# A change to a kernel

A Trainium2 kernel in raw Bass. Each change is traced through the code before it is run; then its result is given, and at the end why.

## The inputs

From the reference program:

~~~python
kernel_name = 'mk_gps_d1_gnn_r8_09e7db'
~~~

The reference program's inputs, by name, type and shape:

~~~text
x: float32 [6250, 512]
src: int32 [100000]
dst: int32 [100000]
L0_gnn_W_src: float32 [512, 512]
L0_gnn_b_src: float32 [512]
L0_gnn_W_dst: float32 [512, 512]
L0_gnn_b_dst: float32 [512]
L0_gnn_W_val: float32 [512, 512]
L0_gnn_b_val: float32 [512]
L0_gnn_attn_l: float32 [8, 64]
L0_gnn_attn_r: float32 [8, 64]
L0_mix_Wq: float32 [512, 512]
L0_mix_Wk: float32 [512, 512]
L0_mix_Wv: float32 [512, 512]
L0_mix_Wo: float32 [512, 512]
L0_mix_omega_q: float32 [64, 64]
L0_mix_omega_k: float32 [64, 64]
L0_ffn_gate_w: float32 [1, 512, 8]
L0_ffn_experts: float32 [8, 512, 512]
~~~

## The kernel

This version passes the check below. Parts that the changes do not touch are left out, as marked.

~~~python
import concourse.bass as bass
from concourse import mybir
from contextlib import ExitStack
FP32 = mybir.dt.float32
INT32 = mybir.dt.int32
BF16 = mybir.dt.bfloat16
ALU = mybir.AluOpType
ACT = mybir.ActivationFunctionType
AX = mybir.AxisListType
N, D = 6250, 512
E = 100000
H, F = 8, 64
P = 125
T = N // P
ET = E // P
KC = D // 128
GT = 2 * P
G = N // GT
C = H // 2
NCH = 16
CL = E // NCH
CT = CL // P
X = 8
CAP = N // X
SLOT = 112
XT = 7
XR = SLOT * XT
# ... lines 28 to 33 stand in the diff
LOGLAG = 2
EARLY = 5
XW = D + 2
F1 = F + 1
DV = H * F1
NX = XT
AHEAD = 5
XA = X * XT
QN = 4
TS = 10
NOBODY = 1.0e6
TC = 8
TP = ET // TC
HALF = T // 2
TB = 4
NB = -(-CT // TB)
EPS_LN = 1e-5
EPS_PHI = 1e-8
FCLAMP = 50.0
FAR = -1.0e30
BITS = 30
SINK = 8
SCALE = F ** -0.5
def block_tiles(k):
    return NCH * (min(TB * k + TB, CT) - TB * k)
def logits_by(k):
    return sum(block_tiles(j) for j in range(k, NB, 2))
class Steps:
    def __init__(self, eng, sem, passed=None):
        self.passed = passed
        self.eng, self.sem, self.base, self.n, self.i, self.per = eng, sem, 0, 0, 0, 0
    def loop(self, i, per):
        if self.per == 0:
            self.base += self.n
        self.n, self.i, self.per = 0, i, per
    def end(self, trips):
        assert self.n == self.per, (self.n, self.per)
        self.base, self.n, self.i, self.per = self.base + trips * self.per, 0, 0, 0
    def done(self, ins, apart=False):
        self.n += 1
        ins.then_inc(self.sem, 1)
# ... lines 75 to 83 left out
        for n, f in stages:
            if n <= c < T + n:
                f(c - n)
    for c in range(LAG):
        step(c)
    if steps:
        steps.n -= per * LAG
    with eng.Fori(LAG, T) as c:
        if steps:
            steps.loop(c, per)
        for n, f in stages:
            f(c - n)
    if steps:
        steps.end(T)
    for c in range(T, T + LAG):
        step(c)
def rev(a):
    return a[:, ::-1]
def gps_layer(nc, x, srcT, dstT, dst, W_src, b_src, W_dst, b_dst, W_val, b_val, attn_l, attn_r,
              Wq, Wk, Wv, Wo, omega_q, omega_k, gate_w, experts, out):
    ctx = ExitStack()
    with ctx:
        def sb(name, shape, dt=FP32):
            return ctx.enter_context(nc.sbuf_tensor(name, shape, dt))
        def sem(name):
            return ctx.enter_context(nc.semaphore(name))
        def dram(name, shape):
            return nc.dram_tensor(name, shape, FP32, kind="Internal").ap()
        el_tab = dram("el_tab", (N, H))
        er_tab = dram("er_tab", (N, H))
        val_tab = dram("val_tab", (N, DV))
        xm_tab = dram("xm_tab", (N, D))
        er_starts = dram("er_starts", (E, H))
        R1 = sb("R1", [128, 26024])
        R2 = sb("R2", [128, 16384])
        xnT_all = R1[:, 0:KC * N].rearrange("p (k n) -> p k n", k=KC)
        scan_d = R1[:, 0:CL]
        scan_x = R1[:, CL:2 * CL]
        scan_m = R1[:, 2 * CL:3 * CL]
        scan_p = R1[:, 3 * CL:4 * CL + 1]
        acc = R1[0:P, 0:T * XW].rearrange("p (t n) -> p t n", t=T)
# ... lines 125 to 134 stand in the diff
        topf, top_hi, top_lo = [rcnt_[0:TP, TC * k:TC * k + TC] for k in (1, 2, 3)]
        p_starts, t_iota = R2[0:TP, 2500:2500 + P + 1], R2[0:TP, 2700:2700 + T]
        past = R2[0:TP, 0:TC * (P + 1)].rearrange("p (c q) -> p c q", c=TC)
        in_p = R2[0:TP, 1010:1010 + TC * P].rearrange("p (c q) -> p c q", c=TC)
        in_t = R2[0:TP, 2050:2050 + TC * T].rearrange("p (c q) -> p c q", c=TC)
        lt_sb = [R2[0:2 * H, 14592 + GT * s_:14592 + GT * s_ + GT] for s_ in range(2)]
        look = R2[0:P, 0:ET * H]
        exp_w = R2[:, 0:X * KC * D].rearrange("p (e k n) -> p e k n", e=X, k=KC)
        s_wsrc = R2[:, 6400:8448].rearrange("p (k n) -> p k n", k=KC)
        s_wdst = R2[:, 8448:10496].rearrange("p (k n) -> p k n", k=KC)
        s_prod = R2[:, 10496:12544].rearrange("p (k n) -> p k n", k=KC)
        s_al = R2[:, 12544:13056]
        s_ar = R2[:, 13056:13568]
        s_bs = R2[:, 13568:14080]
        s_bd = R2[:, 14080:14592]
        src_i = sb("src_i", [P, ET], INT32)
        dst_i = sb("dst_i", [P, ET], INT32)
        negdst = sb("negdst", [P, ET])
        elr_all = negdst[:, :].rearrange("p (a t h) -> p a t h", a=2, h=H)
        ident = sb("ident", [128, 128])
        ones = sb("ones", [128, 128])
        halves = sb("halves", [128, 128])
        before = sb("before", [128, 128])
        omk = sb("omk", [128, 128])
        omq = sb("omq", [128, 128])
        half2 = sb("half2", [128, 2])
        bval = R2[0:P, 15632:16144]
        welr = R2[:, 16144:16208].rearrange("p (k n) -> p k n", k=KC)
        belr = R2[0:P, 16208:16224]
        gw = sb("gw", [128, KC, X])
        eps = sb("eps", [128, 1])
# ... lines 166 to 172 stand in the diff
            _, v_ = nc.values_load_multi_w_load_instructions(pairs[0:1, bass.ds(c, 1), 0:2].rearrange("p a n -> p (a n)"), engines=(eng_type,),
                                                             min_val=0, max_val=ET // 2 - 1)
            return v_
        work = sb("work", [128, 6400])
        def wk(a, n):
            return work[:, a:a + n]
        x_in = [wk(1024 * b, 1024).rearrange("p (j n) -> p j n", j=2) for b in range(NXI)]
        ln_st6 = [wk(6144 + 12 * b, 12).rearrange("p (j n) -> p j n", j=2) for b in range(2)]
        ln_mv = [wk(6168 + 4 * b, 4).rearrange("p (j n) -> p j n", j=2) for b in range(2)]
        ln_std = [wk(6176 + 2 * b, 2) for b in range(2)]
        ln_rstd = [wk(6180 + 2 * b, 2) for b in range(2)]
        st6 = wk(4128, 12).rearrange("p (j n) -> p j n", j=2)
        mv = wk(4140, 4).rearrange("p (j n) -> p j n", j=2)
        xT = [wk(1000 * b, 1000).rearrange("p (k n) -> p k n", k=KC) for b in range(2)]
        ts = wk(2000, 1000)
        ts3 = ts.rearrange("p (k n) -> p k n", k=KC)
        ts2 = wk(3000, 1000)
        ts23 = ts2.rearrange("p (k n) -> p k n", k=KC)
        phi = wk(4000, 1024).rearrange("p (j n) -> p j n", j=2)
        vext = wk(5024, 1032).rearrange("p (j c n) -> p j c n", j=2, c=C)
        nk = wk(6056, 16).rearrange("p (j n) -> p j n", j=2)
        vout = R2[0:P, 14592:14592 + 2 * DV].rearrange("p (j n) -> p j n", j=2)
        vout4 = vout.rearrange("p j (h f) -> p j h f", h=H)
        xm = [wk(1024 * b, 1024).rearrange("p (j n) -> p j n", j=2) for b in range(2)]
        rq = wk(2048, 1000)
        attnT = [wk(3048 + 1000 * b, 1000).rearrange("p (k n) -> p k n", k=KC) for b in range(2)]
        targets = [work[0:P, 5048 + 512 * b:5560 + 512 * b].rearrange("p (g c h) -> p g c h", c=NCH, h=H) for b in range(2)]
        ends, chunk_of, spread = wk(3700, 4), wk(3704, NCH), wk(3720, 4 * NCH).rearrange("q (k c) -> q k c", k=NCH)
        candv, cfl, last_max, spare = wk(3784, 2 * NCH), wk(3816, 2), wk(3820, NB), wk(5500, TB * P)
        onehot = [wk(2112 + 128 * s, P) for s in range(2)]
        absd = [wk(2368 + 128 * s, P) for s in range(2)]
        iota_f = wk(2624, P)
        one125 = wk(2750, 1)
        zrow = wk(2752, D)
        thr = wk(3266, 1)
        cmp = wk(3272, ET // 2)
        cnt = wk(3674, 2)
        xmb = wk(0, 4 * D).rearrange("p (j n) -> p j n", j=4)
        xn2b = wk(5500, D)
        stds = wk(6024, 2)
        den = wk(4150, H)
        xT6 = wk(4200, 500)
        xT63 = xT6.rearrange("p (k n) -> p k n", k=KC)
        gK, gA, gB, sel, win, pre, cnt_t, keep = [work[0:P, a_:a_ + T * X]
                                                  for a_ in (5100, 2600, 2200, 3000, 3400, 4000, 4400, 5500)]
        gT, hits = wk(5900, 4 * P), wk(3000, 4 * P)
        found, trial, miss, trialw = wk(4800, 1), wk(4802, 1), wk(4804, 1), wk(4810, P)
        same = omk
        slot_s = sb("slot_s", [P, T], INT32)
        slot_g = sb("slot_g", [P, T], INT32)
        noff = sb("noff", [P, T])
        tb = [sb(f"tb{i}", [P, T]) for i in range(3)]
        sm = sb("sm", [P, 8, X])
        smi = sb("smi", [NCH, 1, 1], INT32)
        xsn = [work[0:SLOT, D * s:D * (s + 1)] for s in range(2)]
        xsT = [work[:, 1024 + 448 * s:1472 + 448 * s] for s in range(2)]
        xs = [R1[0:SLOT, D * q:D * (q + 1)] for q in range(NX)]
        ys = [R1[0:SLOT, D * (NX + q):D * (NX + q + 1)] for q in range(NX)]
        hot_b = R1[0:P, 8192:8192 + T * SLOT].rearrange("p (t b) -> p t b", t=T)
        hot_a = R1[0:P, 14000:14000 + T * QN * XA].rearrange("p (t q a) -> p t q a", t=T, q=QN)
        qty = work[0:P, 1920:1920 + T * QN].rearrange("p (t q) -> p t q", q=QN)
        xst = work[0:SLOT, 2200:2200 + QN * XA]
# ... lines 235 to 240 stand in the diff
            return ps[0:rows, b + k // 2, (k % 2) * GT + lo:(k % 2) * GT + lo + n]
        names = """elr_params omega_params xn_ready xnT_ready elr_ready idx_loaded val_params proj_params consts_ready
            row_ready er_zeroed er_ready heads_in el_written pe_passed lt_psum lt_copied ln_var ln_std elr_psum v_psum vg_read lq_psum wo_loaded er_started ert_loaded xm_ready wo_psum
            attn_ready sp_passed xm_back x1_ready x1_kept
            block_summed experts_loaded y_ready xs_normed xs_transposed
            pool_step pool_passed tops_loaded node_ready tops_below tops_psum looked_up_a looked_up_b starts_moved chunk_er iota_ready
            weights_kept tile_free vals_ready slots_ready hots_ready hots_psum onehot_free acc_free welr_ready
            xn_transposed fq_read kt_psum lq_read vg_psum v_copied fk_read fk_psum kt_copied qt_psum
            phi_ready kv_added kv_psum qt_copied fq_psum kvb_ready phiq_ready qkv_psum el_added spread_ready cand_psum fold_psum fold_kept targets_ready seg_t_psum negdst_ready
            f_psum cmp_ready hi_psum weights_ready weights_psum hi_ready msg_ready onehot_ready xT6_ready
            gate_read gate_psum xn2_ready xn2_transposed col_ready col_psum cnt_ready cnt_psum pre_ready
            pre_psum gA_ready gT_psum xsT_copied y_psum act_step var_ready std_ready kexp_done qexp_done dst_t_copied
            er_t_copied shifted dve_step dve_passed dve_misc""".split()
        S = {n: sem(n) for n in names}
        logits_in = [sem(f"logits_in{q}") for q in range(2)]
        x_loaded = [sem(f"x_loaded{b}") for b in range(NXI)]
        xT_loaded = [sem(f"xT_loaded{b}") for b in range(2)]
        val_written = [sem(f"val_written{j}") for j in range(2)]
        xm_in = [sem(f"xm_in{j}") for j in range(2)]
        xm_out = [sem(f"xm_out{j}") for j in range(2)]
        gathered = [sem(f"gathered{q}") for q in range(PAIRS)]
        xs_loaded = [sem(f"xs_loaded{q}") for q in range(NX)]
        out_written = [sem(f"out_written{q}") for q in range(NX)]
        def by_tile(tab):
            return tab.rearrange("(p t) n -> p t n", t=T)
        def tile_rows(tab, t):
            return by_tile(tab)[:, bass.ds(t, 1), :].rearrange("p a n -> p (a n)")
        def pair_rows(tab, g):
            return by_tile(tab)[:, bass.ds(2 * g, 2), :]
        def rows(tab, t):
            return tab[bass.ds(t * P, P), :]
        block = ctx.enter_context(nc.Block())
        @block.sync
        def _(sp_):
            eng = sp_
            wv4 = "(k p) n -> p k n"
            def load_x(g):
                if g >= NXI:
                    eng.wait_ge(S["xn_transposed"], g - NXI + 1)
                eng.dma_start(x_in[g % NXI][0:P, :, :], by_tile(x)[:, 2 * g:2 * g + 2, :]).then_inc(x_loaded[g % NXI], 16)
            el_v, er_v = by_tile(el_tab), by_tile(er_tab)
# ... lines 282 to 286 left out
            with nc.allow_non_contiguous_dma(reason="32-byte rows"):
# ... lines 288 to 304 left out
                eng.dma_start(er_starts.rearrange("(p a r) h -> p a (r h)", p=P, a=16),
                              blank.unsqueeze(1).to_broadcast([P, 16, 400])).then_inc(S["er_zeroed"], 16)
# ... lines 307 to 310 left out
            def load_xT(g, b, used):
                if used is not None:
                    eng.wait_ge(S["v_psum"], used)
                eng.dma_start(xT[b], xnT_all[:, :, bass.ds(g * GT, GT)]).then_inc(xT_loaded[b], 16)
# ... lines 315 to 339 left out
            eng.dma_start(R2[0:P, 8448:8448 + ET * H], er_starts.rearrange("(p r) h -> p (r h)", p=P)).then_inc(S["ert_loaded"], 16)
# ... lines 341 to 357 left out
            def load_xm(t):
                hold(S["xm_back"], 16 * t)
                eng.dma_start(xmb[0:P, bass.ds(t % 4, 1), :].rearrange("p a n -> p (a n)"), rows(xm_tab, t)).then_inc(S["xm_back"], 16)
            def store_x1(t):
                hold(S["x1_ready"], t + 1)
                hold(S["x1_kept"], 16 * t)
                eng.dma_start(rows(out, t), acc[:, bass.ds(t, 1), 0:D].rearrange("p a n -> p (a n)")).then_inc(S["x1_kept"], 16)
# ... lines 365 to 381 left out
        def _(eng):
# ... lines 383 to 407 left out
            for t in range(T):
                eng.indirect_dma_start(out=look[:, P * t:P * t + P].bitcast(INT32), out_offset=None, in_=dst.rearrange("(a b) -> a b", b=P),
                                       in_offset=bass.IndirectOffsetOnAxis(ap=slot_g[:, t:t + 1], axis=0))\
# ... lines 411 to 414 left out
            def gather_logits(k):
                if k + 2 < NB:
                    eng.wait_ge(logits_in[k % 2], 16 * logits_by(k + 2))
                for g in range(TB * k, min(TB * k + TB, CT)):
                    for c in range(NCH):
                        t = c * CT + g
                        eng.indirect_dma_start(out=ELP[:, g, c, :], out_offset=None, in_=el_tab[:, :],
                                               in_offset=bass.IndirectOffsetOnAxis(ap=src_i[:, t:t + 1], axis=0)).then_inc(logits_in[k % 2], 16)
            for k in range(NB - 1, NB - 1 - EARLY, -1):
                gather_logits(k)
            eng.wait_ge(S["heads_in"], 32)
            eng.indirect_dma_start(out=sm[0:NCH, 0, :], out_offset=None, in_=er_tab[:, :],
                                   in_offset=bass.IndirectOffsetOnAxis(ap=smi[0:NCH, 0, 0:1], axis=0)).then_inc(S["chunk_er"], 16)
# ... lines 428 to 430 left out
            for t in range(T):
                eng.indirect_dma_start(out=er_starts[:, :], out_offset=bass.IndirectOffsetOnAxis(ap=slot_s[:, t:t + 1], axis=0),
                                       in_=elr_all[:, 1, t, :], in_offset=None,
                                       bounds_check=E - 1, oob_is_err=False).then_inc(S["er_started"], 16)
            for k in range(NB - 1 - EARLY, -1, -1):
# ... lines 436 to 438 left out
            eng.wait_ge(S["er_t_copied"], NB)
# ... lines 440 to 449 left out
            def gather_pair(u):
                for s in range(2):
                    eng.indirect_dma_start(out=ring[:, (2 * u + s) % RING, :], out_offset=None, in_=val_tab[:, :],
                                           in_offset=bass.IndirectOffsetOnAxis(ap=src_i[:, 2 * u + s:2 * u + s + 1], axis=0))\
                        .then_inc(gathered[u % PAIRS], 16)
            def report(u):
                eng.wait_ge(gathered[u % PAIRS], 32 * (u // PAIRS + 1))
                eng.sem_inc(S["vals_ready"], 2)
            for u in range(ET // 2):
# ... lines 459 to 462 left out
            for u in range(ET // 2 - BEHIND, ET // 2):
# ... lines 464 to 466 left out
            def read_rows(n):
# ... lines 468 to 470 left out
                eng.indirect_dma_start(out=xs[q], out_offset=None, in_=out[:, :],
                                       in_offset=bass.IndirectOffsetOnAxis(ap=xs_tok[:, n:n + 1], axis=0),
# ... lines 473 to 475 left out
            for n in range(XA):
                q = n % NX
                eng.wait_ge(S["y_ready"], n + 1)
                eng.indirect_dma_start(out=out[:, :], out_offset=bass.IndirectOffsetOnAxis(ap=xs_tok[:, n:n + 1], axis=0),
# ... lines 480 to 484 left out
        def _(pe):
            pe.sem_inc(S["tile_free"], RING - 1)
# ... lines 487 to 505 left out
            def logits(g, s):
# ... lines 507 to 511 left out
                for k in range(KC):
                    last = mm(ps[0:2 * H, 4 + s, 0:GT], welr[:, k, :], xnT_all[:, k, bass.ds(g * GT, GT)], k == 0, k == KC - 1)
                last.then_inc(S["lt_psum"], 1)
            def turn_back(g, s):
# ... lines 516 to 521 left out
                for j in range(2):
                    last = pe.transpose(ps[0:P, 6 + s, 16 * j:16 * j + 16], lt_sb[s][:, j * P:j * P + P], ident[0:2 * H, 0:2 * H])
# ... lines 524 to 605 left out
            def sums_of_keys(g, b):
                if not isinstance(g, int) or g >= 2:
                    pe.wait_ge(S["attn_ready"], g - 1)
                for c in range(C):
                    last = mm(chunk(2 * b, c, 0, GT), kob[:, c, :], xnT_all[:, c, bass.ds(g * GT, GT)])
# ... lines 611 to 639 left out
            for k in range(NB):
# ... lines 641 to 648 left out
            mm(ps[0:T, 4, 0:ET // 2], ones[0:1, 0:T], negdst[0:1, :].rearrange("p (u s) -> p u s", s=2)[:, :, 0]).then_inc(S["f_psum"], 1)
            for k in range(NB - 1, -1, -1):
                if k < NB - 2:
                    pe.wait_ge(S["el_added"], NB - 2 - k)
                else:
                    pe.wait_ge(S["dst_t_copied"], NB)
                pe.wait_ge(logits_in[k % 2], 16 * logits_by(k))
                turn_block(ELP, k, k % 2)
            pe.wait_ge(S["er_t_copied"], NB)
# ... lines 658 to 661 left out
            for k in range(NB):
                pe.wait_ge(S["weights_ready"], k + 1)
                if k >= 2:
                    pe.wait_ge(S["weights_kept"], k - 1)
# ... lines 666 to 669 left out
            pe.wait_ge(S["weights_kept"], NB)
            zb16 = zrow.bitcast(BF16)
            def block_sums(c):
# ... lines 673 to 675 left out
                halves_of = [ps[0:P, bass.ds(2 * a + k, 1), 0:DV // 2].rearrange("p a n -> p (a n)") for k in range(2)]
                for o_ in halves_of:
                    mm(o_, zb16[0:1, 0:P], zb16[0:1, 0:DV // 2], True, False)
                def tiles(u, lastone):
                    for s in range(2):
# ... lines 681 to 683 left out
                        row = ring[:, bass.ds((2 * u + s) % RING, 1), :].rearrange("p a n -> p (a n)")
                        m = mm(halves_of[0], onehot[s][0:P, :], row[:, 0:DV // 2], False, stop)
                        if not lastone:
                            m.then_inc(S["tile_free"], 1)
                        mm(halves_of[1], onehot[s][0:P, :], row[:, DV // 2:DV], False, stop).then_inc(S["onehot_free"], 1)
# ... lines 689 to 737 left out
            def product(n, s, e_):
                pe.wait_ge(S["xsT_copied"], n + 1)
                pe.wait_ge(S["y_ready"], max(n - 1, 0) if isinstance(n, int) else n - 1)
                for k in range(KC):
                    last = mm(ps[0:SLOT, 6 + s, :], xsT[s][:, k * SLOT:k * SLOT + SLOT],
                              exp_w[:, bass.ds(e_, 1), k, :].rearrange("p a n -> p (a n)"), k == 0, k == KC - 1)
# ... lines 744 to 755 left out
        def _(act):
            st = Steps(act, S["act_step"])
            fn = act.activation
# ... lines 759 to 771 left out
            def deviation(g, s):
                act.wait_ge(S["ln_var"], g + 1)
                fn(ln_std[s][0:P, :], ln_mv[s][0:P, :, 1], ACT.Sqrt, bias=eps[0:P, :]).then_inc(S["ln_std"], 1)
            def copy_xT(g, s):
                act.wait_ge(S["xn_transposed"], g + 1)
                fn(xnT_all[:, :, bass.ds(g * GT, GT)].rearrange("p (b q) n -> p b q n", q=2),
                   two(2 * s).rearrange("p b (q n) -> p b q n", q=2), ACT.Copy).then_inc(S["xnT_ready"], 1)
            def copy_lt(g, s):
# ... lines 780 to 782 left out
                fn(lt_sb[s], ps[0:2 * H, 4 + s, 0:GT], ACT.Copy).then_inc(S["lt_copied"], 1)
            def copy_logits(g, s):
                act.wait_ge(S["elr_psum"], g + 1)
                fn(elr_all[:, :, bass.ds(2 * g, 2), :], ps[0:P, 6 + s, 0:32].rearrange("p (j a h) -> p a j h", j=2, a=2), ACT.Copy)\
# ... lines 787 to 806 left out
            def group(g):
                act.wait_ge(S["kt_psum"], g + 1)
                act.wait_ge(S["phiq_ready"], g)
                fn(ts, two(0), ACT.Copy, scale=SCALE).then_inc(S["kt_copied"], 1)
                fn(ts2, two(0), ACT.Square, scale=SCALE).then_inc(S["kt_copied"], 1)
                def v_copy(j):
                    act.wait_ge(S["v_psum"], 2 * g + j + 1)
                    act.wait_ge(S["kv_psum"], g)
                    fn(vext[0:P, j, :, 0:128], ps[0:P, 3, :].rearrange("p (c n) -> p c n", c=C), ACT.Copy).then_inc(S["v_copied"], 1)
                v_copy(0)
                for j in range(2):
                    act.wait_ge(S["fk_read"], 4 * g + 2 * j + 2)
                    fn(phi[0:P, j, :], phi[0:P, j, :], ACT.Exp).then_inc(S["kexp_done"], 1)
                    fn(nk[0:P, j, :], nk[0:P, j, :], ACT.Exp, scale=-0.5).then_inc(S["kexp_done"], 1)
                act.wait_ge(S["qt_psum"], g + 1)
                act.wait_ge(S["fk_psum"], 2 * g + 2)
                fn(ts, two(0), ACT.Copy, scale=SCALE).then_inc(S["qt_copied"], 1)
                fn(ts2, two(0), ACT.Square, scale=SCALE).then_inc(S["qt_copied"], 1)
                v_copy(1)
                act.wait_ge(S["fq_read"], g + 1)
                fn(ts, ts, ACT.Exp).then_inc(S["qexp_done"], 1)
                act.wait_ge(S["lq_read"], g + 1)
                fn(ts2, ts2, ACT.Exp, scale=-0.5).then_inc(S["qexp_done"], 1)
            def trip(g):
                group(g)
            trips(act, G, trip)
            act.wait_ge(S["fold_psum"], 1)
            fn(kvb, ps[:, 6, :].rearrange("p (c n) -> p c n", c=C), ACT.Copy).then_inc(S["fold_kept"], 1)
            act.wait_ge(S["fold_psum"], 2)
            fn(w_o, ps[:, 0:C, :], ACT.Copy).then_inc(S["fold_kept"], 1)
            by_block = negdst[:, :].rearrange("p (c g) -> p g c", g=CT)
            def spread_targets(k):
                n = min(TB, CT - TB * k)
                fn(targets[k % 2][:, 0:n, :, :], by_block[:, TB * k:TB * k + n, :].unsqueeze(3).to_broadcast([P, n, NCH, H]), ACT.Copy)\
                    .then_inc(S["targets_ready"], 1)
            act.wait_ge(S["negdst_ready"], 1)
            for k in range(2):
                spread_targets(k)
            def store_xm(g, b):
                act.wait_ge(S["xm_ready"], 2 * g + 2)
                act.dma_start(pair_rows(xm_tab, g), xm[b][0:P, :, :]).then_inc(xm_out[b], 16)
            def trip(i):
                store_xm(2 * i, 0)
                store_xm(2 * i + 1, 1)
            trips(act, G // 2, trip)
            store_xm(G - 1, 0)
            act.wait_ge(S["attn_ready"], G)
            m3 = scan_m.rearrange("q (p g) -> q g p", g=CT)
            for k in range(NB):
                act.wait_ge(S["seg_t_psum"], 2 * k + 1)
                if k + 2 < NB:
                    spread_targets(k + 2)
                act.wait_ge(S["seg_t_psum"], 2 * k + 2)
                n = min(TB, CT - TB * k)
                fn(m3[:, TB * k:TB * k + n, :], ps[:, 2 + k % 2, 0:n * P].rearrange("q (g p) -> q g p", g=n), ACT.Copy).then_inc(S["er_t_copied"], 1)
            ew_v = EW.rearrange("p (c g) h -> p g c h", c=NCH)
            def keep_weights(k):
                act.wait_ge(S["weights_psum"], k + 1)
                n = min(TB, CT - TB * k)
                fn(ew_v[:, TB * k:TB * k + n, :, :], ps[0:P, 6 + k % 2, 0:n * 128].rearrange("p (g c h) -> p g c h", g=n, c=NCH), ACT.Copy)                    .then_inc(S["weights_kept"], 1)
            for k in range(NB):
                act.wait_ge(S["shifted"], k + 1)
                x_ = scan_x[:, TB * k * P:min(TB * k * P + TB * P, CL)]
                fn(x_, x_, ACT.Exp).then_inc(S["weights_ready"], 1)
                if k >= 1:
                    keep_weights(k - 1)
            keep_weights(NB - 1)
            act.wait_ge(S["iota_ready"], 1)
            act.wait_ge(S["hi_ready"], 1)
            def onehots(u, c):
                for s in range(2):
                    k2 = 2 * (u + c) + s
                    fn(absd[s][0:P, :], iota_f[0:P, :], ACT.Abs, bias=negdst[:, bass.ds(2 * u + s, 1)]).then_inc(S["act_step"], 1)
                    act.wait_ge(S["act_step"], k2 + c + 1)
                    act.wait_ge(S["onehot_free"], k2 + 1)
                    fn(onehot[s][0:P, :], absd[s][0:P, :], ACT.Relu, scale=-1.0, bias=1.0).then_inc(S["onehot_ready"], 1)
            def copy_xn2(t):
                act.wait_ge(S["xn2_transposed"], t + 1)
                act.wait_ge(S["gate_psum"], t)
                fn(xT6, ps[:, 4, 0:500], ACT.Copy).then_inc(S["xT6_ready"], 1)
            def block_onehots(c):
                lo, hi = pairs_of(mybir.EngineType.Activation, c)
                with act.If(lo < hi):
                    with act.Fori(lo, hi) as u:
                        onehots(u + 1, c)
                if not isinstance(c, int) or c >= 4:
                    copy_xn2(c - 4)
                fn(iota_f[0:P, :], iota_f[0:P, :], ACT.Identity, bias=one125[0:P, :]).then_inc(S["act_step"], 1)
                act.wait_ge(S["act_step"], 2 * (hi + c) + 2 + c + 1)
                if not isinstance(c, int) or c < T - 1:
                    onehots(hi, c + 1)
                return hi
            def copy_sums(c, hi):
                act.wait_ge(S["onehot_free"], 2 * (hi + c) + 2 + 2)
                a = c % 2
                sums = ps[0:P, bass.ds(2 * a, 2), 0:DV // 2].rearrange("p k (h f) -> p k h f", f=F1)
                fn(acc[:, bass.ds(c, 1), 0:D].rearrange("p a (k h f) -> p (a k) h f", k=2, f=F), sums[:, :, :, 0:F], ACT.Copy)\
                    .then_inc(S["block_summed"], 1)
                fn(accd[:, bass.ds(c, 1), :].rearrange("p a (k h) -> p (a k) h", k=2), sums[:, :, :, F], ACT.Copy)\
                    .then_inc(S["acc_free"], 1)
            def deviation2(t):
                act.wait_ge(S["var_ready"], t + 1)
                fn(stds[0:P, bass.ds(t % 2, 1)], acc[:, bass.ds(t, 1), D + 1:D + 2].rearrange("p a n -> p (a n)"), ACT.Sqrt, bias=eps[0:P, :])\
                    .then_inc(S["std_ready"], 1)
            onehots(0, 0)
            def last_xn2(c):
                if isinstance(c, int) and c >= T - 4:
                    copy_xn2(c)
            staggered(act, ((0, lambda c: copy_sums(c, block_onehots(c))), (2, deviation2), (4, last_xn2)))
            def trip(i):
                for s in range(2):
                    n = 2 * i + s
                    act.wait_ge(S["xs_transposed"], n + 1)
                    act.wait_ge(S["y_psum"], max(n - 1, 0) if isinstance(n, int) else n - 1)
                    fn(xsT[s], ps[:, 4 + s, 0:KC * SLOT], ACT.Copy).then_inc(S["xsT_copied"], 1)
            trips(act, X * XT // 2, trip)
        @block.vector
        def _(v):
            st = Steps(v, S["dve_step"], S["dve_passed"])
            node, start, nxt, tmp = noff[:, :], tb[0][:, :], tb[1][:, :], tb[2][:, :]
            def first_tile():
                v.wait_ge(S["node_ready"], 1)
                v.wait_ge(S["tops_loaded"], 16)
                st.done(v.tensor_copy(topf, tops))
                st.done(v.tensor_tensor(out=past, in0=topf.unsqueeze(2).to_broadcast([TP, TC, P + 1]),
                                        in1=p_starts.unsqueeze(1).to_broadcast([TP, TC, P + 1]), op=ALU.is_lt))
                st.done(v.tensor_reduce(out=top_hi, in_=past[:, :, 1:P + 1], axis=AX.X, op=ALU.add))
                st.done(v.scalar_tensor_tensor(out=top_lo, in0=top_hi, scalar=float(T), in1=topf, op0=ALU.mult, op1=ALU.add))
                st.done(v.tensor_scalar(top_lo, top_lo, float(-N), None, ALU.add))
                st.done(v.tensor_tensor(out=in_p, in0=past[:, :, 1:P + 1], in1=past[:, :, 0:P], op=ALU.subtract))
                st.done(v.tensor_tensor(out=in_t, in0=top_lo.unsqueeze(2).to_broadcast([TP, TC, T]),
                                        in1=t_iota.unsqueeze(1).to_broadcast([TP, TC, T]), op=ALU.is_lt))
# ... lines 939 to 943 left out
            def first_edge(lo, hi, sem_):
# ... lines 945 to 948 left out
                st.done(v.tensor_tensor(out=l3, in0=i3, in1=node[:, lo:hi].unsqueeze(2).to_broadcast([P, n_, P]), op=ALU.is_lt))
# ... lines 950 to 979 left out
            def fold_logit_weights():
                v.wait_ge(S["elr_params"], 96)
                for w_, a_, o_ in ((s_wsrc, s_al, 0), (s_wdst, s_ar, H)):
                    st.done(v.tensor_tensor(out=s_prod, in0=w_, in1=a_.unsqueeze(1).to_broadcast([128, KC, D]), op=ALU.mult))
                    st.done(v.tensor_reduce(out=welr[:, :, o_:o_ + H], in_=s_prod.rearrange("p k (h f) -> p k h f", h=H), axis=AX.X, op=ALU.add))
                for b_, a_, o_ in ((s_bs, s_al, 0), (s_bd, s_ar, H)):
                    st.done(v.tensor_tensor(out=b_, in0=b_, in1=a_, op=ALU.mult))
                    st.done(v.tensor_reduce(out=belr[:, o_:o_ + H], in_=b_[0:P, :].rearrange("p (h f) -> p h f", h=H), axis=AX.X, op=ALU.add))
                st.done(v.tensor_tensor(out=belr[:, 0:H], in0=belr[:, 0:H], in1=belr[:, H:2 * H], op=ALU.add))
                v.sem_inc(S["welr_ready"], 1)
            def add_bias():
                v.wait_ge(S["elr_ready"], G)
                er_ = elr_all[:, 1, :, :]
                v.tensor_tensor(out=er_, in0=er_, in1=belr[:, 0:H].unsqueeze(1).to_broadcast([P, T, H]), op=ALU.add).then_inc(S["er_ready"], 1)
# ... lines 994 to 1019 left out
            st.done(v.memset(vout4[:, :, :, F:F1], 1.0))
            v.wait_ge(S["val_params"], 32)
            v.wait_ge(S["consts_ready"], 2)
            def trip(g):
                st.loop(g, 3)
                def values(j):
                    v.wait_ge(S["vg_psum"], 2 * g + j + 1)
                    v.wait_ge(val_written[j], 16 * g)
                    v.tensor_tensor(out=vout4[:, j, :, 0:F], in0=ps[0:P, 2, :].rearrange("p (h f) -> p h f", h=H),
                                    in1=bval.rearrange("p (h f) -> p h f", h=H), op=ALU.add).then_inc(S["vg_read"], 1)
                values(0)
                for j in range(2):
# ... lines 1032 to 1034 left out
                    v.tensor_scalar(nk[0:P, j, :], ps[0:P, 7, 0:H], EPS_PHI * EPS_PHI, None, ALU.max).then_inc(S["fk_read"], 1)
                for j in range(2):
                    v.wait_ge(S["kexp_done"], 4 * g + 2 * j + 2)
                    st.done(v.tensor_scalar(nk[0:P, j, :], nk[0:P, j, :], EPS_PHI, None, ALU.max))
                    p3 = phi[0:P, j, :].rearrange("p (h m) -> p h m", h=H)
                    v.tensor_tensor(out=p3, in0=p3, in1=nk[0:P, j, :].unsqueeze(2).to_broadcast([P, H, F]), op=ALU.mult)\
# ... lines 1041 to 1051 left out
                v.tensor_tensor(out=xnT_all[:, :, bass.ds(g * GT, GT)], in0=ts3, in1=ts23, op=ALU.mult).then_inc(S["phiq_ready"], 1)
# ... lines 1053 to 1056 left out
            for r in range(2):
                h_ = slice(F * r, F * r + F)
                for c in range(C):
                    v.tensor_copy(kob[h_, c, h_], kv4[h_, c, 128:129].to_broadcast([F, F])).then_inc(S["dve_misc"], 1)
# ... lines 1061 to 1066 left out
            def divide(g, b):
# ... lines 1068 to 1073 left out
                v.tensor_tensor(out=attnT[b], in0=xnT_all[:, :, bass.ds(g * GT, GT)], in1=rq.rearrange("p (k n) -> p k n", k=KC), op=ALU.mult)\
# ... lines 1075 to 1098 left out
            for k in range(NB):
# ... lines 1100 to 1108 left out
            v.wait_ge(S["er_t_copied"], NB)
# ... lines 1110 to 1114 left out
            def columns(k):
                return TB * k * P, min(TB * k * P + TB * P, CL)
            for i, k in enumerate(range(NB - 1, -1, -1)):
                lo, hi = columns(k)
                x_ = scan_x[:, lo:hi]
                v.wait_ge(S["seg_t_psum"], 2 * NB + i + 1)
                v.tensor_tensor(out=x_, in0=x_, in1=ps[:, k % 2, 0:hi - lo], op=ALU.add).then_inc(S["el_added"], 1)
                v.wait_ge(S["el_added"], i + 1)
                st.done(v.scalar_tensor_tensor(out=x_, in0=x_, scalar=0.2, in1=x_, op0=ALU.mult, op1=ALU.max))
                st.done(v.tensor_tensor_scan(out=rev(scan_m[:, lo:hi]), data0=rev(scan_p[:, lo + 1:hi + 1]), data1=rev(x_),
                                             initial=FAR if k == NB - 1 else scan_m[:, hi:hi + 1], op0=ALU.add, op1=ALU.max))
                st.done(v.tensor_tensor_reduce(out=spare[:, 0:hi - lo], in0=scan_d[:, lo:hi], in1=x_, scale=1.0, scalar=3.0 * FAR,
                                               op0=ALU.add, op1=ALU.max, accum_out=last_max[:, k:k + 1]))
            st.done(v.tensor_copy(ends[:, 1:2], scan_m[:, 0:1]))
            st.done(v.tensor_reduce(out=ends[:, 3:4], in_=last_max, axis=AX.X, op=ALU.max))
            st.done(v.tensor_tensor(out=spread, in0=chunk_of.unsqueeze(2).to_broadcast([128, NCH, 4]),
                                    in1=ends.unsqueeze(1).to_broadcast([128, NCH, 4]), op=ALU.mult))
            v.sem_inc(S["spread_ready"], 1)
            v.wait_ge(S["f_psum"], 1)
            v.wait_ge(S["iota_ready"], 1)
            st.done(v.tensor_scalar(cmp[0:T, :], ps[0:T, 4, 0:ET // 2], thr[0:T, :], 0.0, ALU.add, ALU.is_gt))
            st.done(v.tensor_reduce(out=cnt[0:T, 0:1], in_=cmp[0:T, :], axis=AX.X, op=ALU.add))
            st.done(v.tensor_scalar(cnt[0:T, 1:2], cnt[0:T, 0:1], -1.0, 0.0, ALU.add, ALU.max))
            v.sem_inc(S["cmp_ready"], 1)
            v.wait_ge(S["cand_psum"], 1)
            cd = ps[:, 2, 0:4 * NCH].rearrange("q (k b) -> q k b", b=2)
            for side in range(2):
                st.done(v.tensor_scalar(candv, cd[:, :, 0], ends[:, 2 * side:2 * side + 1], FAR, ALU.not_equal, ALU.mult))
                st.done(v.tensor_tensor(out=candv, in0=candv, in1=cd[:, :, 1], op=ALU.add))
                st.done(v.tensor_reduce(out=cfl[:, side:side + 1], in_=candv, axis=AX.X, op=ALU.max))
            v.wait_ge(S["hi_psum"], 1)
            st.done(v.memset(pairs[0:1, 0, 0:1], 0))
            v.tensor_copy(pairs[0:1, :, 1], ps[0:1, 5, 0:T]).then_inc(S["dve_misc"], 1)
            st.done(v.tensor_copy(pairs[0:1, 1:T, 0], ps[0:1, 5, 0:T - 1]))
            v.wait_ge(S["dve_misc"], 2 * C + 2)
            v.sem_inc(S["hi_ready"], 1)
            for k in range(NB):
                lo, hi = columns(k)
                m_, x_ = scan_m[:, lo:hi], scan_x[:, lo:hi]
                st.done(v.tensor_tensor_scan(out=m_, data0=scan_p[:, lo:hi], data1=m_, initial=cfl[:, 0:1] if k == 0 else scan_m[:, lo - 1:lo],
                                             op0=ALU.add, op1=ALU.max))
# ... lines 1156 to 1166 stand in the diff
                with v.If(lo < hi):
                    with v.Fori(lo, hi) as u:
                        messages(u + 1)
            def read_gates(t):
                v.wait_ge(S["gate_psum"], t + 1)
                v.tensor_scalar(gK[:, bass.ds(t * X, X)], ps[0:P, 6, 0:X], 1e-10, None, ALU.max).then_inc(S["gate_read"], 1)
            def slot_of(t):
                return xmb[0:P, bass.ds(t % 4, 1), :].rearrange("p a n -> p (a n)")
            def x1_row(t, lo, hi):
                return acc[:, bass.ds(t, 1), lo:hi].rearrange("p a n -> p (a n)")
            def norm_x1(t):
                v.wait_ge(S["std_ready"], t + 1)
                st.done(v.reciprocal(x1_row(t, D + 1, D + 2), stds[0:P, bass.ds(t % 2, 1)]))
                v.wait_ge(S["xn2_transposed"], t)
                v.tensor_scalar(xn2b[0:P, :], x1_row(t, 0, D), x1_row(t, D, D + 1), x1_row(t, D + 1, D + 2), ALU.subtract, ALU.mult)\
                    .then_inc(S["xn2_ready"], 1)
            def make_x1(t):
                v.wait_ge(S["acc_free"], t + 3)
                a1 = x1_row(t, 0, D)
                st.done(v.tensor_scalar(den[0:P, :], accd[:, bass.ds(t, 1), :].rearrange("p a n -> p (a n)"), 1e-16, None, ALU.max))
                st.done(v.reciprocal(den[0:P, :], den[0:P, :]))
                v.wait_ge(S["block_summed"], t + 1)
                a3 = a1.rearrange("p (h f) -> p h f", h=H)
                st.done(v.tensor_tensor(out=a3, in0=a3, in1=den[0:P, :].unsqueeze(2).to_broadcast([P, H, F]), op=ALU.mult))
                v.wait_ge(S["xm_back"], 16 * (t + 1))
                v.tensor_tensor(out=a1, in0=slot_of(t), in1=a1, op=ALU.add).then_inc(S["x1_ready"], 1)
                v.wait_ge(S["x1_ready"], t + 1)
                v.sem_inc(S["dve_passed"], 1)
# ... lines 1195 to 1200 stand in the diff
                return a_.rearrange("p (t e) -> p t e", e=X)
            def et(a_):
                return a_.rearrange("p (t e) -> p e t", e=X)
            def over_t(a_):
                return a_.unsqueeze(1).to_broadcast([P, T, X])
            def over_e(a_):
                return a_.unsqueeze(2).to_broadcast([P, T, X])
            sa, sr, lose = tb[0], tb[1], tb[2]
            v.wait_ge(S["gate_read"], T)
            st.done(v.tensor_copy(qty[:, :, 0:2], acc[:, :, D:D + 2]))
            st.done(v.tensor_scalar(qty[:, :, 3], noff[:, :], float(-ROWS) - NOBODY, None, ALU.add))
            st.done(v.memset(sa[:, :], 1.0))
            def trip(i):
                st.loop(i, 6)
                st.done(v.tensor_tensor(out=te(gB), in0=te(gK), in1=over_e(sa[:, :]), op=ALU.mult))
                st.done(v.tensor_reduce(out=sm[:, 0, :], in_=et(gB), axis=AX.X, op=ALU.add))
                v.sem_inc(S["col_ready"], 1)
                v.wait_ge(S["col_psum"], i + 1)
                st.done(v.reciprocal(sm[:, 2, :], ps[0:P, 0, 0:X]))
                st.done(v.tensor_tensor(out=te(gB), in0=te(gK), in1=over_t(sm[:, 2, :]), op=ALU.mult))
                st.done(v.tensor_reduce(out=sr[:, :], in_=te(gB), axis=AX.X, op=ALU.add))
                st.done(v.reciprocal(sa[:, :], sr[:, :]))
            trips(v, SINK, trip)
            st.end(SINK)
            st.done(v.tensor_tensor(out=te(gA), in0=te(gB), in1=over_e(sa[:, :]), op=ALU.mult))
            v.sem_inc(S["gA_ready"], 1)
            tail = T * X - 3 * 128
            trial_i, miss_i = trial.bitcast(INT32), miss.bitcast(INT32)
            st.done(v.memset(gT[:, 3 * P:4 * P], -1.0))
            st.done(v.memset(trial_i, 1 << (BITS - 1)))
            v.wait_ge(S["gT_psum"], 1)
            v.tensor_copy(gT[:, 0:3 * P], ps[:, 1, 0:3 * P]).then_inc(S["dve_misc"], 1)
            v.tensor_copy(gT[0:tail, 3 * P:4 * P], ps[0:tail, 1, 3 * P:4 * P]).then_inc(S["dve_misc"], 1)
            v.wait_ge(S["dve_misc"], 2 * C + 4)
            for i in range(BITS):
                b = BITS - 1 - i
                v.tensor_scalar(hits, gT, trial, 0.0, ALU.is_ge, ALU.add, accum_out=found).then_inc(S["cnt_ready"], 1)
                v.wait_ge(S["cnt_psum"], i + 1)
                st.done(v.tensor_scalar(miss_i, ps[:, 2, 0:1], float(CAP), float(1 << b), ALU.is_lt, ALU.mult))
                st.done(v.scalar_tensor_tensor(out=trial_i, in0=miss_i, scalar=(1 << b) >> 1, in1=trial_i,
                                               op0=ALU.bitwise_or, op1=ALU.bitwise_xor))
            v.tensor_copy(trialw[0:X, :], trial[0:X, :].to_broadcast([X, P])).then_inc(S["cnt_ready"], 1)
# ... lines 1243 to 1287 left out
            for k in range(T // TS):
                t_ = slice(TS * k, TS * k + TS)
                st.done(v.tensor_tensor(out=hot_a[:, t_, 0, :], in0=sl_a[:, t_].unsqueeze(2).to_broadcast([P, TS, XA]),
                                        in1=iota_b[:, 0:XA].unsqueeze(1).to_broadcast([P, TS, XA]), op=ALU.is_equal))
                for q in range(QN - 1, 0, -1):
                    v.tensor_tensor(out=hot_a[:, t_, q, :], in0=hot_a[:, t_, 0, :],
                                    in1=qty[:, t_, q].unsqueeze(2).to_broadcast([P, TS, XA]), op=ALU.mult).then_inc(S["dve_misc"], 1)
                v.wait_ge(S["dve_misc"], 2 * C + 4 + (QN - 1) * (k + 1))
                st.done(v.tensor_tensor(out=hot_a[:, t_, 0, :], in0=hot_a[:, t_, 0, :],
                                        in1=qty[:, t_, 0].unsqueeze(2).to_broadcast([P, TS, XA]), op=ALU.mult))
                st.done(v.tensor_tensor(out=hot_b[:, t_, :], in0=sl_b[:, t_].unsqueeze(2).to_broadcast([P, TS, SLOT]),
                                        in1=iota_b.unsqueeze(1).to_broadcast([P, TS, SLOT]), op=ALU.is_equal))
# ... lines 1300 to 1304 left out
            def of_slot(q, n):
                return xst[:, bass.ds(XA * q + n, 1)]
# ... lines 1307 to 1332 left out
def kernel(**inputs):
# ... lines 1334 to 1340 left out
    for name in ("src", "dst"):
        laid[name + "T"] = _np.ascontiguousarray(_np.asarray(inputs[name]).reshape(ET, P).T)
# ... lines 1343 to 1350 left out
~~~

## The check

Each version is built for the chip and then run in the instruction-level simulator with its race detector on. The run must end, and the outputs must be finite and agree with the reference within bounds. A version can fail by a data race, a semaphore race, a deadlock, NaN or inf, wrong values, a read of memory that it has not written, or a refusal by the build. The simulator fills memory that was never written with NaN and refuses most reads of bytes that still belong to an earlier tile. The race detector takes semaphore waits and drains, with what follows from them, as order. Queue order serves between TensorE's matmuls and transposes, except in the row-tile case below; on another engine it does not order a compute instruction's write after an earlier compute instruction's read, whatever the distance. It also counts as data races, when nothing orders them, two engines on one PSUM bank and 32-partition quadrant, reads included; two matmuls from different row tiles of one tiling mode into one bank and quadrant; and two Pool instructions in which different Q7 cores both read or both write the same 16 partitions, the cores being counted from each operand's start partition. A wait on an engine's compute instruction covers its earlier compute instructions. Most reads of SBUF or PSUM bytes last written under another tensor's name are refused, padding included.

## Change 1, to the kernel above

~~~diff
--- before.py
+++ after.py
@@ -28,6 +28,7 @@
 ROWS = X * XR
 RING = 16
 PAIRS = RING // 2
+WPAIRS = 32
 BEHIND = 3
 LAG = 5
 NXI = 6
@@ -125,10 +126,12 @@
         rcnt = sb("rcnt", [P, T])
         rcnt_ = rcnt[:, :]
         EW = R2[0:P, 0:ET * H].rearrange("p (t h) -> p t h", h=H)
+        EW2 = R2[0:P, 0:ET * H + 2 * H].rearrange("p (u h) -> p u h", h=2 * H)
+        RINGLO = ET * H + 2 * H
         WS = [R2[:, 6400 + 2048 * i:8448 + 2048 * i].rearrange("p (k n) -> p k n", k=KC) for i in range(4)]
         w_vg, w_k, w_v, w_q = WS
         w_o = WS[0]
-        ring = R2[0:P, 6400:6400 + RING * DV].rearrange("p (s n) -> p s n", s=RING)
+        ring = R2[0:P, RINGLO:RINGLO + RING * DV].rearrange("p (s n) -> p s n", s=RING)
         ELP = R2[0:P, 0:ET * H].rearrange("p (g c h) -> p g c h", c=NCH, h=H)
         ert = R2[0:P, 8448:8448 + ET * H].rearrange("p (g c h) -> p g c h", c=NCH, h=H)
         tops = rcnt_[0:TP, 0:TC].bitcast(INT32)
@@ -166,7 +169,7 @@
         kvb = R1[:, 25000:25512].rearrange("p (c n) -> p c n", c=C)
         kob = R1[:, 25512:26024].rearrange("p (c n) -> p c n", c=C)
         blank = R1[0:P, 25000:25000 + 400]
-        accd = R2[0:P, 14720:14720 + T * H].rearrange("p (t h) -> p t h", t=T)
+        accd = R2[0:P, RINGLO + RING * DV:RINGLO + RING * DV + T * H].rearrange("p (t h) -> p t h", t=T)
         kvacc = sb("kvacc", [128, 2, 258])
         pairs = sb("pairs", [1, T, 4], INT32)
         def pairs_of(eng_type, c):
@@ -235,6 +238,8 @@
         xs_tok = work[0:SLOT, 2430:2430 + XA].bitcast(INT32)
         iota_b = work[0:P, 4940:4940 + SLOT]
         ps = ctx.enter_context(nc.psum_tensor("ps", [128, 8, 512], FP32))
+        weights = ps[0:P, 5, :].rearrange("p (s h) -> p s h", h=H)
+        weights2 = ps[0:P, 5, :].rearrange("p (u h) -> p u h", h=2 * H)
         def two(b, rows=128):
             return ps[0:rows, b:b + 2, 0:500]
         def chunk(b, k, lo, n, rows=128):
@@ -1156,11 +1161,17 @@
                 st.done(v.scalar_tensor_tensor(out=m_, in0=scan_d[:, lo:hi], scalar=cfl[:, 1:2], in1=m_, op0=ALU.add, op1=ALU.max))
                 v.tensor_tensor(out=x_, in0=x_, in1=m_, op=ALU.subtract).then_inc(S["shifted"], 1)
             v.wait_ge(S["weights_kept"], NB)
+            def move_weights(u):
+                v.tensor_copy(weights2[:, bass.ds(u % WPAIRS, 1), :].rearrange("p a h -> p (a h)"),
+                              EW2[:, bass.ds(u, 1), :].rearrange("p a h -> p (a h)")).then_inc(S["weights_kept"], 1)
             def messages(u):
+                v.wait_ge(S["vals_ready"], 2 * u + 1)
+                move_weights(u + 1)
+                v.wait_ge(S["weights_kept"], NB + u + 1)
                 for s in range(2):
                     v.wait_ge(S["vals_ready"], 2 * u + s + 1)
                     r3 = ring[:, bass.ds((2 * u + s) % RING, 1), :].rearrange("p a (h f) -> p (a h) f", h=H)
-                    w_ = EW[:, bass.ds(2 * u + s, 1), :].rearrange("p a h -> p (a h)").unsqueeze(2).to_broadcast([P, H, F1])
+                    w_ = weights[:, bass.ds((2 * u + s) % (2 * WPAIRS), 1), :].rearrange("p a h -> p (a h)").unsqueeze(2).to_broadcast([P, H, F1])
                     v.tensor_tensor(out=r3, in0=r3, in1=w_, op=ALU.mult).then_inc(S["msg_ready"], 1)
             def block_messages(c):
                 lo, hi = pairs_of(mybir.EngineType.DVE, c)
@@ -1195,6 +1206,7 @@
                 st.done(v.bn_stats(out=st6[0:P, 0, :], in_=a1), apart=True)
                 st.done(v.bn_aggr(out=mv[0:P, 0, :], in_=st6[0:P, 0, :]))
                 v.tensor_copy(x1_row(t, D, D + 2), mv[0:P, 0, :]).then_inc(S["var_ready"], 1)
+            move_weights(0)
             messages(0)
             staggered(v, ((0, block_messages), (3, norm_x1), (1, make_x1), (5, read_gates)), st, 6)
             def te(a_):
~~~

### Trace

Step 1. The diff, hunk by hunk.
- `WPAIRS = 32` is a new constant.
- `EW2` views R2 columns 0 to 6416 as 401 pairs of 16. `RINGLO` = 6416. `ring` moves from 6400..14720 to 6416..14736.
- `accd` moves from 14720..15120 to 14736..15136.
- `weights` and `weights2` view PSUM bank 5, partitions 0..124, as 64 slots of 8 and 32 slots of 16.
- `move_weights` is a new DVE copy from R2 to bank 5, incrementing `weights_kept`. `messages` gains two waits and reads bank 5 instead of `EW`.
- `move_weights(0)` is issued before `messages(0)`.

Step 2. Sizes. P = 125, T = 50, ET = 800, H = 8, DV = 520, CT = 50, NB = 13. 16*520 = 8320, and 6416 + 8320 = 14736. Then 14736 + 400 = 15136, which is inside R2's 16384. Bank 5 holds 512 fp32 values: 512/8 = 64 = 2*WPAIRS and 512/16 = 32 = WPAIRS. No allocation grows.

Step 3. What was in the bytes that `ring` gains, 14720..14736? `ert` covers 8448..14848, and `vout` (14592..15632) and `lt_sb` lay there earlier. The old ring already covered `ert` up to 14720, and `ert` is one tensor read in blocks. Pool holds `eng.wait_ge(S["er_t_copied"], NB)` ahead of the value gathers, which covers every block of `ert`. `ert` itself is loaded over `vout`. The shift needs nothing further here.

Step 4. What was in the bytes that `accd` gains, 15120..15136? They are part of `vout` j = 1 (15112..15632), whose readers are the value stores. ACT writes `accd` only after `onehot_free`, hence after PE matmuls on gathered rows of `val_tab`. Those gathers need the stores of both halves to be finished; the exact Pool wait is left out, but the old `accd` already reached 15112..15120 in the same half. `bval` starts at 15632 and is untouched. In `accd` writer and reader use the one view, so the shift is consistent.

Step 5. Are the copy and the multiply legal? `v.tensor_copy(weights2..., EW2...)` writes fp32 into PSUM from VectorE, which the Trainium skill's PSUM page allows for 4-byte types. The `tensor_tensor` has `r3` in SBUF and `w_` in PSUM: one PSUM tensor input, the limit on that page. All operands start at partition 0, so the quadrant hang does not arise. Shapes: [125,16] to [125,16]; `w_` is [125,8] broadcast to [125,8,65], as `r3`.

Step 6. Do slots agree? u = 0: copy to pair slot 0, that is slots 0 and 1; `messages(0)` reads (0+s)%64 = 0, 1. u = 33: pair slot 1 is slots 2 and 3; (66+s)%64 = 2, 3. u = 399: 399%32 = 15 is slots 30 and 31; 798%64 = 30 and 799%64 = 31. They agree.

Step 7. Index bounds of `move_weights(u + 1)`. `messages(u + 1)` runs with loop values below hi ≤ 399, so at most `messages(399)`, which calls `move_weights(400)`. `EW2` has 401 pairs, so index 400 is legal: columns 6400..6416. Are those bytes written? ACT wrote them in `fn(w_o, ps[:, 0:C, :], ACT.Copy)`, with `w_o` at 6400..8448 of the same R2, and the new ring no longer touches them. DVE comes after it through ACT's `weights_kept`. The values go to pair slot 16 and no message uses them.

Step 8. Read after write on bank 5. `move_weights(0)` raises `weights_kept` to NB+1 = 14. `messages(0)` issues move 1 (count 15) and waits for NB+0+1 = 14, so move 0 is complete. For u = 200 it waits for 214; moves 0..200 make 13+201 = 214. For u = 399 it waits for 413, move 399's increment. The copies complete in DVE order, so the count identifies the move wanted. The reads are ordered.

Step 9. Write after read on bank 5. Move u+1 overwrites pair slot (u+1)%32, last read by `messages(u-31)`. DVE queue order does not serve, so a wait must. Example u = 31: move 32 overwrites slot 0, read by `messages(0)`. Before it, `messages(30)` waited for `weights_kept` ≥ NB+31, which is move 30. Move 30 was issued in `messages(29)`, after the multiplies of `messages(28)` and everything earlier. A wait on an engine's compute instruction covers its earlier compute instructions, so `messages(0)` is finished. For u = 398 the same chain covers `messages(395)`, while the need is `messages(367)`. The margin is ample, even without the `vals_ready` chain through Pool and PE.

Step 10. Is sharing `weights_kept` between ACT and DVE a semaphore race? DVE increments only after `v.wait_ge(S["weights_kept"], NB)`, by which time ACT has made all 13 of its increments. PE's waits are for at most k-1 and NB, which cannot be met by a DVE increment in place of an ACT one. DVE's later waits exceed 13 and add only DVE's ordered increments. No threshold can be met two ways.

Step 11. Who else touches bank 5 meanwhile? Earlier, PE puts the pair bounds in `ps[0:1, 5, 0:T]`; DVE waited for `hi_psum`, and its reads end with increments followed by `v.wait_ge(S["dve_misc"], 2 * C + 2)` and later DVE waits. `weights_psum` uses banks 6 and 7. In the block phase `halves_of` uses banks 2a+k, so 0 to 3; ACT reads bank 4 in `copy_xn2` and banks 0 to 3 in `copy_sums`; gates are in bank 6. The PE lines for xn2 and gates are left out, but every printed consumer reads 4 or 6. Sinkhorn and the search use 0, 1 and 2. Bank 5 returns with `xsT` copies (4+s), after routing that itself follows all messages on DVE. No printed line collides.

Step 12. The expert load over `EW2`: its wait is left out. The last `EW2` read, move 400, precedes the multiplies of `messages(399)` on DVE, and the load over `ring` must follow the PE reads of those messages. The new read is therefore earlier than the old last read of `EW`.

Step 13. Deadlock? The added `vals_ready` wait for 2u+1 is the same value as the s = 0 wait below it. The `weights_kept` wait is met by a copy already issued. `st` counts are unaffected, since the copies use no `st.done`, so 6 per trip stands.

Step 14. Weighing. Values are bitwise the same fp32 weights, only read from another memory. The riskiest access is the overwrite of a bank 5 slot after its read 32 pairs earlier; `v.wait_ge(S["weights_kept"], NB + u + 1)` in the intervening messages closes it. The remaining doubt is in hidden PE lines that might use bank 5. The forecast is that the version passes.

Verdict before the run: it passes the check (chance of passing: 88 in 100).

### Result

The version passed the check. It also gave the right result on a Trainium2 chip.

## Why change 1 passed

A near version failed with a data race:

~~~text
PsumBankConflict: PSUM bank conflict (core 0): Activation WRITE(ps) and the earlier DVE READ(ps) both use PSUM bank 5, partitions 0-31, and nothing orders them: the earlier instruction is DVE instruction #875 and engine Activation is only synchronized with DVE instructions through #869.
Prior Instruction I-12791 : DVE TensorTensor out=[dt.float32@R2_set:R[DVE_tmp_12800][[16384, 125], [1, 520]]] in=[dt.float32@R2_set:R[DVE_tmp_12800][[16384, 125], [1, 520]], dt.float32@ps_set:R[DVE_tmp_12810][[4096, 125], [1, 8], [0, 65]]] op=AluOpType.mult  update:S[msg_ready]++1
[cut]
~~~

From that version to this one (the hunks that bear on the fault; 2 others are left out):

~~~diff
--- before.py
+++ after.py
@@ -880,6 +879,4 @@
             act.wait_ge(S["iota_ready"], 1)
             act.wait_ge(S["hi_ready"], 1)
-            act.wait_ge(S["weights_kept"], NB)
-            fn(weights2[:, 0:WAHEAD + 1, :], EW2[:, 0:WAHEAD + 1, :], ACT.Copy).then_inc(S["weights_kept"], WAHEAD + 1)
             def onehots(u, c):
                 for s in range(2):
@@ -889,7 +886,4 @@
                     act.wait_ge(S["onehot_free"], k2 + 1)
                     fn(onehot[s][0:P, :], absd[s][0:P, :], ACT.Relu, scale=-1.0, bias=1.0).then_inc(S["onehot_ready"], 1)
-            def weights_to_psum(u):
-                fn(weights2[:, bass.ds(u % WPAIRS, 1), :].rearrange("p a h -> p (a h)"),
-                   EW2[:, bass.ds(u, 1), :].rearrange("p a h -> p (a h)"), ACT.Copy).then_inc(S["weights_kept"], 1)
             def copy_xn2(t):
                 act.wait_ge(S["xn2_transposed"], t + 1)
@@ -901,5 +895,4 @@
                     with act.Fori(lo, hi) as u:
                         onehots(u + 1, c)
-                        weights_to_psum(u + 1 + WAHEAD)
                 if not isinstance(c, int) or c >= 4:
                     copy_xn2(c - 4)
@@ -1169,5 +1162,10 @@
                 v.tensor_tensor(out=x_, in0=x_, in1=m_, op=ALU.subtract).then_inc(S["shifted"], 1)
             v.wait_ge(S["weights_kept"], NB)
+            def move_weights(u):
+                v.tensor_copy(weights2[:, bass.ds(u % WPAIRS, 1), :].rearrange("p a h -> p (a h)"),
+                              EW2[:, bass.ds(u, 1), :].rearrange("p a h -> p (a h)")).then_inc(S["weights_kept"], 1)
             def messages(u):
+                v.wait_ge(S["vals_ready"], 2 * u + 1)
+                move_weights(u + 1)
                 v.wait_ge(S["weights_kept"], NB + u + 1)
                 for s in range(2):
@@ -1209,4 +1207,5 @@
                 st.done(v.bn_aggr(out=mv[0:P, 0, :], in_=st6[0:P, 0, :]))
                 v.tensor_copy(x1_row(t, D, D + 2), mv[0:P, 0, :]).then_inc(S["var_ready"], 1)
+            move_weights(0)
             messages(0)
             staggered(v, ((0, block_messages), (3, norm_x1), (1, make_x1), (5, read_gates)), st, 6)
~~~

The easiest place to break was bank 5 itself. `weights` and `weights2` are two views of one PSUM bank, and `messages` reads it throughout the block phase.

In the near version the Activation queue filled it, with `weights_to_psum(u + 1 + WAHEAD)` beside `onehots(u + 1, c)`. Writing `WAHEAD` pairs ahead was meant to choose other slots, but it used the same bank. Its message names an Activation write and an earlier DVE read, `I-12791`, a TensorTensor with a `ps` input, so a `messages` multiply. Activation was synchronized only through DVE #869 while that read was #875. The write is likely the one in `weights_to_psum`. The deciding rule is the check's, and the Trainium skill's PSUM page has it too: two engines on one bank and quadrant need an order, whatever the columns.

Here `v.tensor_copy(weights2[...], EW2[...])` puts writer and reader on DVE, and no printed line has another engine on bank 5 in that phase. What remains is order within DVE. `v.wait_ge(S["weights_kept"], NB + u + 1)` makes move u land before `messages(u)` reads it. The same wait one message earlier completes DVE work long before a slot is refilled 32 pairs later. Activation's 13 increments all precede DVE's first, behind `v.wait_ge(S["weights_kept"], NB)`.

The trace in hindsight. Steps 8, 9 and 11 decided it: read after write, overwrite after read, and who else touches bank 5. Recounted: 13+201 = 214 at u = 200; 13+400 = 413 at u = 399; 400%32 = 16; move 399 refills the slot of `messages(367)`, with `messages(395)` already covered. Steps 4, 11 and 12 rested partly on left-out lines: the Pool wait before the gathers, PE's lines for xn2 and the gates, and the wait before the expert load. The simulator pass settles those doubts for the check, and the chip run gave the right result.

To carry over. When an operand moves into a PSUM bank that is refilled while it is being read, check which engine refills it: slots far apart in one bank and quadrant do not separate two engines, while one engine for both needs only its own waits or drains for read-after-write and reuse.
